# A change to a kernel

A Trainium2 kernel in raw Bass for eight cores. Each change is traced through the code before it is run; then its result is given, and at the end why.

## The inputs

From the reference program:

~~~python
kernel_name = 'mk_prb_d1_jaxref_1024_f09f45'
~~~

The reference program's inputs, by name, type and shape, before any split over the cores:

~~~text
L0_attn_hidden_states: float32 [4, 4096, 1024]
L0_attn_Wq: float32 [1024, 1024]
L0_attn_bq: float32 [1024]
L0_attn_Wk: float32 [1024, 1024]
L0_attn_bk: float32 [1024]
L0_attn_Wv: float32 [1024, 1024]
L0_attn_bv: float32 [1024]
L0_ffn_w1: float32 [4096, 1024]
L0_ffn_b1: float32 [4096]
L0_ffn_w2: float32 [1024, 4096]
L0_ffn_b2: float32 [1024]
L0_ffn_gamma: float32 [1024]
L0_ffn_beta: float32 [1024]
~~~

## The kernel

This version passes the check below. Parts that the changes do not touch are left out, as marked.

~~~python
import contextlib
import math
import numpy as np
import ml_dtypes
import concourse.bass as bass
import concourse.mybir as mybir
from concourse.bass_utils import run_bass_kernel_spmd
F32 = mybir.dt.float32
BF16 = mybir.dt.bfloat16
F16 = mybir.dt.float16
F8 = mybir.dt.float8e4
AF = mybir.ActivationFunctionType
ALU = mybir.AluOpType
AX = mybir.AxisListType
BFDT = ml_dtypes.bfloat16
B, S, H = 4, 4096, 1024
HALF = S // 2
FF = 4096
NT_K = S // 128
NT_Q = HALF // 128
SCORE_SCALE = 2.0 / math.sqrt(512.0)
EPS = 1e-5
MAGIC = 1536.0
MAGIC32 = 12582912.0
MV = 0
C0, WV, RW = 4, 5, 6
RIN = 8
RSD = 12
NMR = 16
AMX = 20
SX = 22
MAGP, MAGN = 24, 25
EB = 26
QM = 28
LS = 30
RL = 32
TOT = 34
MW = 36
SW = 38
HM, HA = 40, 42
# ... lines 41 to 43 left out
RQ = 64
ABS_STEP = (1, 1, 2, 2, 2, 2, 2, 1)
def build_nc():
    nc = bass.Bass("TRN2", target_bir_lowering=False, detect_race_conditions=False,
                   dynamic_dma_scratch_size=8192)
    d = {}
    for name, shape, dt in [
            ("x_keys", [S, H], F32),
# ... lines 52 to 58 left out
        d[name] = nc.dram_tensor(name, shape, dt, kind="ExternalInput").ap()
    out_d = nc.dram_tensor("out", [HALF, H], F32, kind="ExternalOutput").ap()
    part_d = nc.dram_tensor("partial", [HALF, H], F32).ap()
    q_d = nc.dram_tensor("q_sp", [NT_Q, 128, H], BF16).ap()
    xq_d = nc.dram_tensor("xq_sp", [NT_Q, 128, H], BF16).ap()
    w1q_d = nc.dram_tensor("w1q_sp", [8, 128, 4096], F8).ap()
    w2q_d = nc.dram_tensor("w2q_sp", [8, 128, 4096], F8).ap()
    def wsrc(k):
        t = d["w1_c"] if k < 32 else d["w2_c"]
        return t[(k % 32) // 4, :, (k % 4) * 1024:(k % 4 + 1) * 1024]
    def wdst(k):
        t = w1q_d if k < 32 else w2q_d
        return t[(k % 32) // 4, :, (k % 4) * 1024:(k % 4 + 1) * 1024]
    with contextlib.ExitStack() as es:
        def sb(stk, name, shape, dt):
            return stk.enter_context(nc.sbuf_tensor(name, shape, dt))
        def sem(name):
            return es.enter_context(nc.semaphore(name))
        big0 = sb(es, "big0", [128, 32768], BF16)
# ... lines 78 to 82 left out
        pb = [es.enter_context(nc.psum_tensor(f"pb{i}", [128, 512], F32)) for i in range(8)]
        def stc(i, n=1):
            return st[:, i:i + n]
        with contextlib.ExitStack() as es_a:
# ... lines 87 to 96 left out
            def stage_k(pi):
                return big0[:, 4096 + pi * 2048:4096 + (pi + 1) * 2048].bitcast(F32)
# ... lines 99 to 136 left out
            with nc.Block("phaseA") as blk:
                @blk.sync
                def _(e):
                    def load_x(t):
                        if t >= 4:
                            e.wait_ge(a_xn, t - 3)
                            if t - 4 < NT_Q:
                                e.wait_ge(a_ln2, t - 3)
                        e.dma_start(out=x[t % 4][:], in_=d["x_keys"][t * 128:(t + 1) * 128, :]).then_inc(a_x[t % 4], 16)
# ... lines 146 to 188 left out
                def _(e):
                    e.memset(stc(MAGP), MAGIC)
                    e.memset(stc(MAGN), -MAGIC).then_inc(a_mag, 1)
                    e.dma_start(out=gamma, in_=d["gamma_bc"]).then_inc(a_gb, 16)
                    e.dma_start(out=beta, in_=d["beta_bc"]).then_inc(a_gb, 16)
                    e.wait_ge(a_gb, 32)
                    for f in range(NT_Q):
                        e.wait_ge(a_ln2, f + 1)
                        e.tensor_tensor(out=ln2[f % 4], in0=ln2[f % 4], in1=gamma, op=ALU.mult).then_inc(a_gm, 1)
                        e.wait_ge(a_gm, f + 1)
                        e.tensor_tensor(out=ln2[f % 4], in0=ln2[f % 4], in1=beta, op=ALU.add).then_inc(a_bt, 1)
                @blk.tensor
                def _(e):
                    k = 0
                    def product(n, j, wsb, cast):
                        nonlocal k
                        g, pi = n // 4, 2 * (n % 4) + j
                        bank = pb[k % 4]
                        if k >= 4:
                            e.wait_ge(a_ev, k - 3)
                        if g == 0:
                            e.wait_ge(cast, pi + 1)
                        if n % 4 == 0:
                            e.wait_ge(a_xnT, 4 * g + 4)
                        for dj in range(8):
                            mm = e.matmul(bank[:], wsb[:, pi * 1024 + dj * 128:pi * 1024 + (dj + 1) * 128],
                                          xnT[g % 2][:, dj * 512:(dj + 1) * 512], start=(dj == 0), stop=(dj == 7))
                        mm.then_inc(a_mm, 1)
                        k += 1
                    def xn_transposes(t):
                        e.wait_ge(a_xn, t + 1)
                        if t >= 2:
                            e.wait_ge(a_xnT, t - 1)
                        dst = pb[4 + t % 2].bitcast(BF16)
                        for j in range(8):
                            tr = e.transpose(dst[:, j * 128:(j + 1) * 128],
                                             big1[:, t * 1024 + j * 128:t * 1024 + (j + 1) * 128], identb[:])
                        tr.then_inc(a_trx, 1)
                    def xq_transposes(f):
                        e.wait_ge(a_qz, f + 1)
                        if f >= 2:
                            e.wait_ge(a_xqT, f - 1)
                        dst = pb[6 + f % 2].bitcast(F16)
                        for j in range(8):
                            tr = e.transpose(dst[:, j * 128:(j + 1) * 128], xqf[f % 3][:, j * 128:(j + 1) * 128],
                                             identh[:])
                        tr.then_inc(a_trq, 1)
                    e.wait_ge(a_c, 64)
                    for t in range(4):
                        xn_transposes(t)
                    for n in range(32):
                        product(n, 0, wk, a_wkc)
                        if n + 4 < NT_K:
                            xn_transposes(n + 4)
                        product(n, 1, wk, a_wkc)
                        if n < 16:
                            product(n, 0, wq, a_wqc)
                            product(n, 1, wq, a_wqc)
                            xq_transposes(n)
# ... lines 248 to 344 left out
                def _(e):
                    for n in range(-5, 32):
                        t = n + 4
                        if 0 <= t < NT_K:
                            g = t // 4
                            e.wait_ge(a_trx, t + 1)
                            if g >= 2 and t % 4 == 0:
                                e.wait_ge(a_mm, bank_no(4 * (g - 1)))
                            e.copy(xnT[g % 2][:].rearrange("p (j f) -> p j f", j=8)[:, :, (t % 4) * 128:(t % 4 + 1) * 128],
                                   pb[4 + t % 2].bitcast(BF16)[:].rearrange("p (j f) -> p j f", j=8)).then_inc(a_xnT, 1)
                        t = n + 5
                        if t < NT_K:
                            p = t % 2
                            own = t < NT_Q
                            w = 2 if own else 1
                            e.wait_ge(a_rin, t + 1)
                            if t >= 2:
                                e.wait_ge(a_nmr, t - 1)
                            e.activation(out=stc(RSD + 2 * p, w), in_=stc(RIN + 2 * p, w), func=AF.Sqrt).then_inc(a_rsd, 1)
                            e.wait_ge(a_nmr, t + 1)
                            if t == 8:
                                e.wait_ge(a_wqc, 8)
                            if t == 24:
                                e.wait_ge(a_mm, 64)
                            e.activation(out=big1[:, t * 1024:(t + 1) * 1024], in_=x[t % 4][:], func=AF.Identity,
                                         scale=stc(RSD + 2 * p), bias=stc(NMR + 2 * p)).then_inc(a_xn, 1)
                            if own:
                                if t >= 4:
                                    e.wait_ge(a_qz, t - 3)
                                e.activation(out=ln2[t % 4], in_=x[t % 4][:], func=AF.Identity,
                                             scale=stc(RSD + 2 * p + 1), bias=stc(NMR + 2 * p + 1)).then_inc(a_ln2, 1)
                        f = n + 2
                        if 0 <= f < NT_Q:
                            if f == 0:
                                e.wait_ge(a_mag, 1)
                            if f >= 3:
                                e.wait_ge(a_trq, f - 2)
                            e.wait_ge(a_sx, f + 1)
                            e.activation(out=xqf[f % 3][:], in_=ln2[f % 4], func=AF.Identity, scale=stc(SX + f % 2),
                                         bias=stc(MAGP)).then_inc(a_qz, 1)
                        if 0 <= n < NT_Q:
                            e.wait_ge(a_trq, n + 1)
                            if n >= 2:
                                e.wait_ge(a_xsp[n % 2], 16 * (n // 2))
                            e.activation(out=xqT[n % 2][:], in_=pb[6 + n % 2].bitcast(F16)[:], func=AF.Identity,
                                         bias=stc(MAGN)).then_inc(a_xqT, 1)
        with contextlib.ExitStack() as es_b:
            wv = sb(es_b, "wv", [128, 8192], BF16)
            fb = sb(es_b, "fb", [128, 4096], F32)
            pr = sb(es_b, "pr", [128, 4096], BF16)
            pt = sb(es_b, "pt", [128, 4096], BF16)
            ob = sb(es_b, "ob", [128, H], BF16)
            obT = sb(es_b, "obT", [128, H], BF16)
            xr = [sb(es_b, f"xr{i}", [128, H], F32) for i in range(2)]
            bb = sb(es_b, "bb", [128, H], F32)
            stg = sb(es_b, "stg", [128, 4096], F32)
            onesf = sb(es_b, "onesf", [128, 128], F32)
            wsum = sb(es_b, "wsum", [128, 64], F32)
            mx8 = sb(es_b, "mx8", [128, 8], F32)
            lp = [sb(es_b, f"lp{i}", [128, 8], F32) for i in range(2)]
            prh = pr.bitcast(F16)
            wst = [stg[:, i * 1024:(i + 1) * 1024] for i in range(3)]
            wob = stg[:, 3072:3584].bitcast(BF16)
            wof = [stg[:, 3584 + i * 256:3584 + (i + 1) * 256].bitcast(F8) for i in range(2)]
            w1s = [big0[:, c * 4096:c * 4096 + 2048].bitcast(F8) for c in range(8)]
            w2s = [big1[:, c * 4096:c * 4096 + 2048].bitcast(F8) for c in range(8)]
            FB, OB, VB = pb[0:4], pb[4:6], pb[6:8]
            p_bb = sem("p_bias_loaded")
            p_bbs = sem("p_bias_summed")
            p_one = sem("p_ones_set")
            p_in = [sem(f"p_tile_loaded{i}") for i in range(2)]
            p_x = [sem(f"p_residual_loaded{i}") for i in range(2)]
            p_xa = sem("p_residual_biased")
            p_st = [sem(f"p_residual_stored{i}") for i in range(2)]
            p_ws = [sem(f"p_stage_loaded{i}") for i in range(3)]
            p_wvc = sem("p_wv_cast")
            p_abA = sem("p_abs_summed_act")
            p_abV = sem("p_abs_summed_dve")
# ... lines 423 to 428 left out
            p_sp = [sem(f"p_w_spilled{i}") for i in range(2)]
            p_w1 = [sem(f"p_w1_loaded{i}") for i in range(8)]
            p_w2 = [sem(f"p_w2_loaded{i}") for i in range(8)]
            p_b1 = sem("p_b1_loaded")
            p_f = sem("p_front_bank_done")
            p_fev = sem("p_front_bank_evicted")
            p_ge = sem("p_gelu_done")
# ... lines 436 to 450 left out
            p_od = sem("p_ffn_out_made")
            def abs_chunks(i, c):
                if not 1 <= i <= 5:
                    return []
                k0 = 13 * (i - 1) + sum(ABS_STEP[:c])
                return [k for k in range(k0, k0 + ABS_STEP[c]) if k < 64]
            def quant_chunk(i, c):
                return 8 * (i - 6) + c if 6 <= i <= 13 else None
            with nc.Block("pipeline") as blk:
                @blk.sync
                def _(e):
                    def stage(u):
                        if u >= 3:
                            v = u - 3
                            if v < 8:
                                e.wait_ge(p_wvc, v + 1)
                            elif v < 72:
                                k = v - 8
                                if k % 2:
                                    e.wait_ge(p_abV, k // 2 + 1)
                                else:
                                    e.wait_ge(p_abA, k // 2 + 1)
                            else:
                                e.wait_ge(p_q2, v - 71)
                        src = d["wv_c"][u] if u < 8 else wsrc((u - 8) % 64)
                        e.dma_start(out=wst[u % 3], in_=src).then_inc(p_ws[u % 3], 16)
                    def spill(k):
                        e.wait_ge(p_wq, k + 1)
                        e.dma_start(out=wdst(k), in_=wof[k % 2]).then_inc(p_sp[k % 2], 16)
                    def follow(i, c):
                        for k in abs_chunks(i, c):
                            stage(8 + k + 3)
                        k = quant_chunk(i, c)
                        if k is not None:
                            if k + 3 < 64:
                                stage(72 + k + 3)
                            spill(k)
                    for u in range(11):
                        stage(u)
                    for i in range(17):
                        if i == 16:
                            for c in range(8):
                                e.wait_ge(p_pv, 8 * 15 + c + 1)
                                e.dma_start(out=w2s[c], in_=w2q_d[c]).then_inc(p_w2[c], 16)
                        for c in range(8):
                            follow(i, c)
                        if i == 14:
                            e.wait_ge(p_sp[0], 16 * 32)
                            e.wait_ge(p_sp[1], 16 * 32)
                            for c in range(8):
                                e.wait_ge(p_f, 8 * 15 + c + 1)
                                e.dma_start(out=w1s[c], in_=w1q_d[c]).then_inc(p_w1[c], 16)
                                if c == 0:
                                    e.dma_start(out=stg[:], in_=d["b1_bc"]).then_inc(p_b1, 16)
                @blk.gpsimd
                def _(e):
                    def load_x(t):
                        e.dma_start(out=xr[t % 2][:], in_=d["x_keys"][t * 128:(t + 1) * 128, :]).then_inc(p_x[t % 2], 16)
                    def bias_x(t):
                        e.wait_ge(p_x[t % 2], 16 * (t // 2 + 1))
                        e.tensor_tensor(out=xr[t % 2][:], in0=xr[t % 2][:], in1=bb[:], op=ALU.add).then_inc(p_xa, 1)
                    e.memset(onesf[:], 1.0).then_inc(p_one, 1)
                    e.dma_start(out=bb[:], in_=d["bv_bc"]).then_inc(p_bb, 16)
                    e.dma_start(out=xr[0][:], in_=d["b2_bc"]).then_inc(p_bb, 16)
                    for u in range(8):
                        e.wait_ge(p_ws[u % 3], 16 * (u // 3 + 1))
                        e.tensor_copy(wv[:, u * 1024:(u + 1) * 1024], wst[u % 3]).then_inc(p_wvc, 1)
                    e.wait_ge(p_bb, 32)
                    e.tensor_tensor(out=bb[:], in0=bb[:], in1=xr[0][:], op=ALU.add).then_inc(p_bbs, 1)
                    e.wait_ge(p_bbs, 1)
                    load_x(0)
                    load_x(1)
                    bias_x(0)
                    bias_x(1)
                    for i in range(33):
                        if i + 2 < 32:
                            t = i + 2
                            e.wait_ge(p_f, 8 * i + 8)
                            src = q_d[t] if t < 16 else xq_d[t - 16]
                            e.dma_start(out=tin[t % 2][:], in_=src).then_inc(p_in[t % 2], 16)
                        if 17 <= i:
                            j = i - 17
                            e.wait_ge(p_od, 2 * j + 2)
                            e.dma_start(out=out_d[j * 128:(j + 1) * 128, :], in_=xr[j % 2][:]).then_inc(p_st[j % 2], 16)
                        if 16 <= i < 32:
                            j = i - 16
                            e.wait_ge(p_st[j % 2], 16 * (8 + j // 2))
                            if j == 0:
                                e.wait_ge(p_st[0], 16 * 8)
                            e.dma_start(out=xr[j % 2][:], in_=part_d[j * 128:(j + 1) * 128, :]).then_inc(p_x[j % 2], 16)
                        if 1 <= i <= 16:
                            t = i - 1
                            e.wait_ge(p_wev, 2 * t + 2)
                            e.dma_start(out=part_d[t * 128:(t + 1) * 128, :], in_=xr[t % 2][:]).then_inc(p_st[t % 2], 16)
                            if t + 2 < 16:
                                e.wait_ge(p_st[t % 2], 16 * (t // 2 + 1))
                                load_x(t + 2)
                                bias_x(t + 2)
                    e.wait_ge(p_st[0], 16 * 16)
                    e.wait_ge(p_st[1], 16 * 16)
                @blk.tensor
                def _(e):
                    def front(t, c):
                        k = 8 * t + c
                        if k >= 4:
                            e.wait_ge(p_fev, k - 3)
                        if c == 0 and t >= 2:
                            e.wait_ge(p_in[t % 2], 16 * (t // 2))
                        if t == 16:
                            e.wait_ge(p_w1[c], 16)
                        for j in range(8):
                            mm = e.matmul(FB[k % 4][:], tin[t % 2][:, j * 128:(j + 1) * 128],
                                          (big0[:, c * 4096 + j * 512:c * 4096 + (j + 1) * 512] if t < 16
                                           else w1s[c][:, j * 512:(j + 1) * 512]),
                                          start=(j == 0), stop=(j == 7))
                        mm.then_inc(p_f, 1)
                    def second(t, c):
                        e.wait_ge(p_tr[c], 16 * (t + 1))
                        if c == 0 and 1 <= t <= 16:
                            e.wait_ge(p_oa, 2 * t)
                        if c == 0 and t > 16:
                            e.wait_ge(p_od, 2 * (t - 16))
                        if t == 16:
                            e.wait_ge(p_w2[c], 16)
                        for s in range(4):
                            for h in range(2):
                                mm = e.matmul(OB[h][:], pt[:, c * 512 + s * 128:c * 512 + (s + 1) * 128],
                                              (big1[:, c * 4096 + s * 1024 + h * 512:c * 4096 + s * 1024 + (h + 1) * 512]
                                               if t < 16 else w2s[c][:, s * 1024 + h * 512:s * 1024 + (h + 1) * 512]),
                                              start=(c == 0 and s == 0), stop=(c == 7 and s == 3))
                        mm.then_inc(p_pv, 1)
                    def out_transposes(t):
                        e.wait_ge(p_oa, 2 * t + 2)
# ... lines 584 to 589 left out
                    def out_product(t):
                        e.wait_ge(p_ot, t + 1)
                        if t == 0:
                            e.wait_ge(p_wvc, 8)
                        for h in range(2):
                            for j in range(8):
# ... lines 596 to 599 left out
                    for i in range(-1, 32):
# ... lines 601 to 613 left out
                        if 1 <= i <= 16:
                            if i == 6:
                                e.wait_ge(p_mw, 3)
                            out_product(i - 1)
                        for c in range(8):
# ... lines 619 to 623 left out
                def _(e):
# ... lines 625 to 627 left out
                    def score_evict(t, c):
                        k = 8 * t + c
                        e.wait_ge(p_f, k + 1)
                        if t:
                            e.wait_ge(p_ex, k - 7)
                        if c == 0 and t:
                            e.wait_ge(p_sm, nm)
                        e.tensor_scalar(out=fb[:, c * 512:(c + 1) * 512], in0=FB[k % 4][:], scalar1=1.0, scalar2=-3.0e38,
                                        op0=ALU.mult, op1=ALU.max, accum_out=mx8[:, c:c + 1]).then_inc(p_fev, 1)
                    def row_max(t):
                        nonlocal nm
                        e.wait_ge(p_fev, 8 * t + 8)
                        e.reduce_max(stc(QM), mx8[:], axis=AX.X).then_inc(p_sm, 1)
                        e.wait_ge(p_sm, nm + 1)
                        e.tensor_scalar(out=stc(EB + t % 2), in0=stc(QM), scalar1=-SCORE_SCALE, scalar2=None,
                                        op0=ALU.mult).then_inc(p_eb, 1)
                        nm += 1
                    def hidden_evict(t, c):
                        k = 8 * t + c
                        e.wait_ge(p_f, k + 1)
                        if t == 16:
                            e.wait_ge(p_ex, k - 7)
                        else:
                            e.wait_ge(p_qz, k - 135)
                        if t == 16 and c == 0:
                            e.wait_ge(p_b1, 16)
                            e.wait_ge(p_mw, 3)
                        e.scalar_tensor_tensor(out=fb[:, c * 512:(c + 1) * 512], in0=FB[k % 4][:],
                                               scalar=stc(RQ + t - 16), in1=stg[:, c * 512:(c + 1) * 512], op0=ALU.mult,
                                               op1=ALU.add).then_inc(p_fev, 1)
                    def hidden_max(t, c):
                        nonlocal nh
                        e.wait_ge(p_ge, 8 * (t - 16) + c + 1)
                        if c == 0 and nh:
                            e.wait_ge(p_hm, nh)
                        e.reduce_max(mx8[:, c:c + 1], fb[:, c * 512:(c + 1) * 512], axis=AX.X,
                                     apply_absolute_value=True).then_inc(p_hm, 1)
                        nh += 1
                    def hidden_scale(t):
                        nonlocal nh
                        p = t % 2
                        e.wait_ge(p_hm, nh)
                        e.reduce_max(stc(HM), mx8[:], axis=AX.X).then_inc(p_hm, 1)
                        e.wait_ge(p_hm, nh + 1)
                        e.tensor_scalar(out=stc(HA), in0=stc(HM), scalar1=EPS, scalar2=1.0 / 127.0, op0=ALU.max,
                                        op1=ALU.mult).then_inc(p_hm, 1)
                        e.wait_ge(p_hm, nh + 2)
                        e.reciprocal(stc(SX2 + p), stc(HA)).then_inc(p_sx, 1)
                        e.tensor_tensor(out=stc(SC2 + p), in0=stc(HA), in1=stc(MW + 1), op=ALU.mult).then_inc(p_hm, 1)
                        nh += 3
                    def centre(t, c):
                        e.wait_ge(p_qz, 8 * (t - 16) + c + 1)
                        e.tensor_scalar(out=pr[:, c * 512:(c + 1) * 512], in0=prh[:, c * 512:(c + 1) * 512],
                                        scalar1=-MAGIC, scalar2=None, op0=ALU.add).then_inc(p_ce, 1)
                    def softmax_sum(t):
                        nonlocal nl
                        e.wait_ge(p_ex, 8 * t + 8)
                        e.reduce_sum(stc(LS), lp[t % 2][:], axis=AX.X).then_inc(p_l, 1)
                        e.wait_ge(p_l, nl + 1)
                        e.reciprocal(stc(RL + t % 2), stc(LS)).then_inc(p_l, 1)
                        nl += 2
                    def abs_sum(k):
                        u = 8 + k
                        e.wait_ge(p_ws[u % 3], 16 * (u // 3 + 1))
                        e.reduce_sum(wsum[:, k:k + 1], wst[u % 3], axis=AX.X, apply_absolute_value=True).then_inc(p_abV, 1)
                    def quantize(k):
                        u = 72 + k
                        e.wait_ge(p_ws[u % 3], 16 * (u // 3 + 1))
                        e.tensor_scalar(out=wst[u % 3], in0=wst[u % 3], scalar1=stc(SW + (k >= 32)), scalar2=MAGIC32,
                                        op0=ALU.mult, op1=ALU.add).then_inc(p_q1, 1)
                        e.wait_ge(p_q1, k + 1)
                        if k:
                            e.wait_ge(p_wq, k)
                        e.tensor_scalar(out=wob, in0=wst[u % 3], scalar1=-MAGIC32, scalar2=-1.0,
                                        op0=ALU.add, op1=ALU.max).then_inc(p_q2, 1)
                        e.wait_ge(p_q2, k + 1)
                        if k >= 2:
                            e.wait_ge(p_sp[k % 2], 16 * (k // 2))
                        e.tensor_scalar(out=wof[k % 2], in0=wob, scalar1=1.0, scalar2=None,
                                        op0=ALU.min, saturate=False).then_inc(p_wq, 1)
                    for i in range(-1, 32):
                        if i >= 17:
                            t = i - 1
                            j = t - 16
                            e.wait_ge(p_x[j % 2], 16 * (8 + j // 2 + 1))
                            e.wait_ge(p_hm, nh)
                            e.wait_ge(p_pv, 8 * t + 8)
                            for h in range(2):
                                e.scalar_tensor_tensor(out=xr[j % 2][:, h * 512:(h + 1) * 512], in0=OB[h][:],
                                                       scalar=stc(SC2 + t % 2), in1=xr[j % 2][:, h * 512:(h + 1) * 512],
                                                       op0=ALU.mult, op1=ALU.add).then_inc(p_od, 1)
                        if i >= 16:
                            centre(i, 0)
                            centre(i, 1)
                        for c in range(8):
                            if c == 3:
                                if 1 <= i <= 16:
                                    t = i - 1
                                    e.wait_ge(p_xa, t + 1)
                                    for h in range(2):
                                        e.wait_ge(p_wvm, 2 * t + h + 1)
                                        e.tensor_tensor(out=xr[t % 2][:, h * 512:(h + 1) * 512], in0=VB[h][:],
                                                        in1=xr[t % 2][:, h * 512:(h + 1) * 512],
                                                        op=ALU.add).then_inc(p_wev, 1)
                            if i + 1 < 16:
                                score_evict(i + 1, c)
# ... lines 734 to 740 left out
                            if c == 0:
                                if i == 6:
                                    e.wait_ge(p_abA, 32)
                                    e.wait_ge(p_abV, 32)
                                    e.reduce_sum(stc(TOT, 2), wsum[:].rearrange("p (a k) -> p a k", a=2),
                                                 axis=AX.X).then_inc(p_tot, 1)
                                    e.wait_ge(p_bc, 1)
                                    e.tensor_scalar(out=stc(MW, 2), in0=VB[0][:, 0:2], scalar1=1.0 / (float(H) * FF),
                                                    scalar2=EPS, op0=ALU.mult, op1=ALU.max).then_inc(p_mw, 1)
                                    e.wait_ge(p_mw, 1)
                                    e.reciprocal(stc(SW, 2), stc(MW, 2)).then_inc(p_mw, 1)
                                    e.tensor_scalar(out=stc(RQ, 16), in0=stc(A127, 16), scalar1=stc(MW), scalar2=None,
                                                    op0=ALU.mult).then_inc(p_mw, 1)
                                    e.wait_ge(p_mw, 3)
                            if c == 1:
                                if 1 <= i <= 16:
# ... lines 757 to 769 left out
                            for k in abs_chunks(i, c):
                                if k % 2:
                                    abs_sum(k)
                            k = quant_chunk(i, c)
                            if k is not None:
                                quantize(k)
                    e.wait_ge(p_x[1], 16 * 16)
                    e.wait_ge(p_hm, nh)
                    e.wait_ge(p_pv, 8 * 32)
                    for h in range(2):
                        e.scalar_tensor_tensor(out=xr[1][:, h * 512:(h + 1) * 512], in0=OB[h][:], scalar=stc(SC2 + 1),
                                               in1=xr[1][:, h * 512:(h + 1) * 512], op0=ALU.mult,
                                               op1=ALU.add).then_inc(p_od, 1)
                @blk.scalar
                def _(e):
                    def exp(t, c):
                        e.wait_ge(p_eb, t + 1)
                        if c == 0 and t >= 2:
                            e.wait_ge(p_l, 2 * (t - 1))
                        if t:
                            e.wait_ge(p_tr[c], 16 * t)
                        e.activation(out=pr[:, c * 512:(c + 1) * 512], in_=fb[:, c * 512:(c + 1) * 512], func=AF.Exp,
                                     scale=SCORE_SCALE, bias=stc(EB + t % 2),
                                     accum_out=lp[t % 2][:, c:c + 1]).then_inc(p_ex, 1)
                    def out_evict(t):
                        e.wait_ge(p_l, 2 * t + 2)
                        e.wait_ge(p_pv, 8 * t + 8)
                        if t:
                            e.wait_ge(p_otr, t)
                        for h in range(2):
                            e.activation(out=ob[:, h * 512:(h + 1) * 512], in_=OB[h][:], func=AF.Identity,
                                         scale=stc(RL + t % 2)).then_inc(p_oa, 1)
                    def quant(t, c):
                        e.wait_ge(p_sx, t - 15)
                        e.wait_ge(p_tr[c], 16 * t)
                        e.activation(out=prh[:, c * 512:(c + 1) * 512], in_=fb[:, c * 512:(c + 1) * 512], func=AF.Identity,
                                     scale=stc(SX2 + t % 2), bias=stc(MAGP)).then_inc(p_qz, 1)
                    def gelu(t, c):
                        e.wait_ge(p_fev, 8 * t + c + 1)
                        e.activation(out=fb[:, c * 512:(c + 1) * 512], in_=fb[:, c * 512:(c + 1) * 512],
                                     func=AF.Gelu).then_inc(p_ge, 1)
                    def abs_sum(k):
                        u = 8 + k
                        e.wait_ge(p_ws[u % 3], 16 * (u // 3 + 1))
                        if k:
                            e.wait_ge(p_abA, k // 2)
                        e.activation(out=wob, in_=wst[u % 3], func=AF.Abs,
                                     accum_out=wsum[:, k:k + 1]).then_inc(p_abA, 1)
                    def transpose(t, c):
                        if t < 16:
                            e.wait_ge(p_ex, 8 * t + c + 1)
                        else:
                            e.wait_ge(p_ce, 8 * (t - 16) + c + 1)
                        if t:
                            e.wait_ge(p_pv, 8 * (t - 1) + c + 1)
                        e.dma_start_transpose(
                            out=pt[:, c * 512:(c + 1) * 512].rearrange("p (s q) -> p s q", s=4),
                            in_=pr[:, c * 512:(c + 1) * 512]).then_inc(p_tr[c], 16)
                    for i in range(32):
                        if i < 16:
                            exp(i, 0)
                            for c in range(1, 8):
                                exp(i, c)
                                transpose(i, c - 1)
                            transpose(i, 7)
                            if i:
                                out_evict(i - 1)
                            for c in range(8):
                                if i == 15:
                                    gelu(16, c)
# ... lines 840 to 842 left out
                        else:
                            for c in range(4):
                                quant(i, c)
                            if i == 16:
                                out_evict(15)
                            transpose(i, 0)
                            transpose(i, 1)
                            for c in range(8):
                                if c < 2:
                                    quant(i, 2 * c + 4)
                                    quant(i, 2 * c + 5)
                                if i + 1 < 32:
                                    gelu(i + 1, c)
                                if c < 6:
                                    transpose(i, c + 2)
    return nc
_NC_CACHE = []
def kernel(**inputs):
    X = np.ascontiguousarray(np.asarray(inputs["L0_attn_hidden_states"],
# ... lines 862 to 876 left out
    def feature_chunks(w):
        return np.ascontiguousarray(w.T[:, perm].reshape(8, 128, 8, 128).transpose(2, 1, 0, 3).reshape(8, 128, H))
# ... lines 879 to 915 left out
~~~

## The check

Each version is built for the chip and then run in the instruction-level simulator with its race detector on. The run must end, and the outputs must be finite and agree with the reference within bounds. A version can fail by a data race, a semaphore race, a deadlock, NaN or inf, wrong values, a read of memory that it has not written, or a refusal by the build. The simulator fills memory that was never written with NaN and refuses most reads of bytes that still belong to an earlier tile.

## Change 1, to the kernel above

~~~diff
--- before.py
+++ after.py
@@ -45,7 +45,7 @@
 ABS_STEP = (1, 1, 2, 2, 2, 2, 2, 1)
 def build_nc():
     nc = bass.Bass("TRN2", target_bir_lowering=False, detect_race_conditions=False,
-                   dynamic_dma_scratch_size=8192)
+                   dynamic_dma_scratch_size=4096)
     d = {}
     for name, shape, dt in [
             ("x_keys", [S, H], F32),
@@ -397,15 +397,15 @@
             obT = sb(es_b, "obT", [128, H], BF16)
             xr = [sb(es_b, f"xr{i}", [128, H], F32) for i in range(2)]
             bb = sb(es_b, "bb", [128, H], F32)
-            stg = sb(es_b, "stg", [128, 4096], F32)
+            stg = sb(es_b, "stg", [128, 5120], F32)
             onesf = sb(es_b, "onesf", [128, 128], F32)
             wsum = sb(es_b, "wsum", [128, 64], F32)
             mx8 = sb(es_b, "mx8", [128, 8], F32)
             lp = [sb(es_b, f"lp{i}", [128, 8], F32) for i in range(2)]
             prh = pr.bitcast(F16)
-            wst = [stg[:, i * 1024:(i + 1) * 1024] for i in range(3)]
-            wob = stg[:, 3072:3584].bitcast(BF16)
-            wof = [stg[:, 3584 + i * 256:3584 + (i + 1) * 256].bitcast(F8) for i in range(2)]
+            wst = [stg[:, i * 1024:(i + 1) * 1024] for i in range(4)]
+            wob = stg[:, 4096:4608].bitcast(BF16)
+            wof = [stg[:, 4608 + i * 256:4608 + (i + 1) * 256].bitcast(F8) for i in range(2)]
             w1s = [big0[:, c * 4096:c * 4096 + 2048].bitcast(F8) for c in range(8)]
             w2s = [big1[:, c * 4096:c * 4096 + 2048].bitcast(F8) for c in range(8)]
             FB, OB, VB = pb[0:4], pb[4:6], pb[6:8]
@@ -416,7 +416,7 @@
             p_x = [sem(f"p_residual_loaded{i}") for i in range(2)]
             p_xa = sem("p_residual_biased")
             p_st = [sem(f"p_residual_stored{i}") for i in range(2)]
-            p_ws = [sem(f"p_stage_loaded{i}") for i in range(3)]
+            p_ws = [sem(f"p_stage_loaded{i}") for i in range(4)]
             p_wvc = sem("p_wv_cast")
             p_abA = sem("p_abs_summed_act")
             p_abV = sem("p_abs_summed_dve")
@@ -454,90 +454,53 @@
                     return []
                 k0 = 13 * (i - 1) + sum(ABS_STEP[:c])
                 return [k for k in range(k0, k0 + ABS_STEP[c]) if k < 64]
-            def quant_chunk(i, c):
-                return 8 * (i - 6) + c if 6 <= i <= 13 else None
             with nc.Block("pipeline") as blk:
                 @blk.sync
                 def _(e):
-                    def stage(u):
-                        if u >= 3:
-                            v = u - 3
-                            if v < 8:
-                                e.wait_ge(p_wvc, v + 1)
-                            elif v < 72:
-                                k = v - 8
-                                if k % 2:
-                                    e.wait_ge(p_abV, k // 2 + 1)
-                                else:
-                                    e.wait_ge(p_abA, k // 2 + 1)
-                            else:
-                                e.wait_ge(p_q2, v - 71)
-                        src = d["wv_c"][u] if u < 8 else wsrc((u - 8) % 64)
-                        e.dma_start(out=wst[u % 3], in_=src).then_inc(p_ws[u % 3], 16)
-                    def spill(k):
-                        e.wait_ge(p_wq, k + 1)
-                        e.dma_start(out=wdst(k), in_=wof[k % 2]).then_inc(p_sp[k % 2], 16)
-                    def follow(i, c):
-                        for k in abs_chunks(i, c):
-                            stage(8 + k + 3)
-                        k = quant_chunk(i, c)
-                        if k is not None:
-                            if k + 3 < 64:
-                                stage(72 + k + 3)
-                            spill(k)
-                    for u in range(11):
-                        stage(u)
-                    for i in range(17):
-                        if i == 16:
-                            for c in range(8):
-                                e.wait_ge(p_pv, 8 * 15 + c + 1)
-                                e.dma_start(out=w2s[c], in_=w2q_d[c]).then_inc(p_w2[c], 16)
-                        for c in range(8):
-                            follow(i, c)
-                        if i == 14:
-                            e.wait_ge(p_sp[0], 16 * 32)
-                            e.wait_ge(p_sp[1], 16 * 32)
-                            for c in range(8):
-                                e.wait_ge(p_f, 8 * 15 + c + 1)
-                                e.dma_start(out=w1s[c], in_=w1q_d[c]).then_inc(p_w1[c], 16)
-                                if c == 0:
-                                    e.dma_start(out=stg[:], in_=d["b1_bc"]).then_inc(p_b1, 16)
-                @blk.gpsimd
-                def _(e):
+                    def transpose(t, c):
+                        if t < 16:
+                            e.wait_ge(p_ex, 8 * t + c + 1)
+                        else:
+                            e.wait_ge(p_ce, 8 * (t - 16) + c + 1)
+                        if t:
+                            e.wait_ge(p_pv, 8 * (t - 1) + c + 1)
+                        e.dma_start_transpose(
+                            out=pt[:, c * 512:(c + 1) * 512].rearrange("p (s q) -> p s q", s=4),
+                            in_=pr[:, c * 512:(c + 1) * 512]).then_inc(p_tr[c], 16)
                     def load_x(t):
                         e.dma_start(out=xr[t % 2][:], in_=d["x_keys"][t * 128:(t + 1) * 128, :]).then_inc(p_x[t % 2], 16)
-                    def bias_x(t):
-                        e.wait_ge(p_x[t % 2], 16 * (t // 2 + 1))
-                        e.tensor_tensor(out=xr[t % 2][:], in0=xr[t % 2][:], in1=bb[:], op=ALU.add).then_inc(p_xa, 1)
-                    e.memset(onesf[:], 1.0).then_inc(p_one, 1)
                     e.dma_start(out=bb[:], in_=d["bv_bc"]).then_inc(p_bb, 16)
                     e.dma_start(out=xr[0][:], in_=d["b2_bc"]).then_inc(p_bb, 16)
-                    for u in range(8):
-                        e.wait_ge(p_ws[u % 3], 16 * (u // 3 + 1))
-                        e.tensor_copy(wv[:, u * 1024:(u + 1) * 1024], wst[u % 3]).then_inc(p_wvc, 1)
-                    e.wait_ge(p_bb, 32)
-                    e.tensor_tensor(out=bb[:], in0=bb[:], in1=xr[0][:], op=ALU.add).then_inc(p_bbs, 1)
+                    load_x(1)
                     e.wait_ge(p_bbs, 1)
                     load_x(0)
-                    load_x(1)
-                    bias_x(0)
-                    bias_x(1)
                     for i in range(33):
                         if i + 2 < 32:
                             t = i + 2
                             e.wait_ge(p_f, 8 * i + 8)
                             src = q_d[t] if t < 16 else xq_d[t - 16]
                             e.dma_start(out=tin[t % 2][:], in_=src).then_inc(p_in[t % 2], 16)
+                        if i == 16:
+                            for c in range(7):
+                                e.wait_ge(p_pv, 8 * 15 + c + 1)
+                                e.dma_start(out=w2s[c], in_=w2q_d[c]).then_inc(p_w2[c], 16)
+                        if i < 32:
+                            transpose(i, 0)
+                            if i == 16:
+                                e.wait_ge(p_pv, 8 * 15 + 8)
+                                e.dma_start(out=w2s[7], in_=w2q_d[7]).then_inc(p_w2[7], 16)
+                            for c in range(1, 8):
+                                transpose(i, c)
                         if 17 <= i:
                             j = i - 17
                             e.wait_ge(p_od, 2 * j + 2)
                             e.dma_start(out=out_d[j * 128:(j + 1) * 128, :], in_=xr[j % 2][:]).then_inc(p_st[j % 2], 16)
-                        if 16 <= i < 32:
-                            j = i - 16
-                            e.wait_ge(p_st[j % 2], 16 * (8 + j // 2))
-                            if j == 0:
-                                e.wait_ge(p_st[0], 16 * 8)
-                            e.dma_start(out=xr[j % 2][:], in_=part_d[j * 128:(j + 1) * 128, :]).then_inc(p_x[j % 2], 16)
+                        if i == 14:
+                            e.wait_ge(p_sp[0], 16 * 16)
+                            e.wait_ge(p_sp[1], 16 * 16)
+                            for c in range(8):
+                                e.wait_ge(p_f, 8 * 15 + c + 1)
+                                e.dma_start(out=w1s[c], in_=w1q_d[c]).then_inc(p_w1[c], 16)
                         if 1 <= i <= 16:
                             t = i - 1
                             e.wait_ge(p_wev, 2 * t + 2)
@@ -545,9 +508,55 @@
                             if t + 2 < 16:
                                 e.wait_ge(p_st[t % 2], 16 * (t // 2 + 1))
                                 load_x(t + 2)
-                                bias_x(t + 2)
+                        if i == 15:
+                            e.wait_ge(p_sp[0], 16 * 32)
+                            e.wait_ge(p_sp[1], 16 * 32)
+                            e.dma_start(out=stg[:, 0:4096], in_=d["b1_bc"]).then_inc(p_b1, 16)
+                        if 16 <= i < 32:
+                            j = i - 16
+                            e.wait_ge(p_st[j % 2], 16 * (8 + j // 2))
+                            if j == 0:
+                                e.wait_ge(p_st[0], 16 * 8)
+                            e.dma_start(out=xr[j % 2][:], in_=part_d[j * 128:(j + 1) * 128, :]).then_inc(p_x[j % 2], 16)
                     e.wait_ge(p_st[0], 16 * 16)
                     e.wait_ge(p_st[1], 16 * 16)
+                @blk.gpsimd
+                def _(e):
+                    def stage(u):
+                        src = d["wv_c"][u] if u < 8 else wsrc((u - 8) % 64)
+                        e.dma_start(out=wst[u % 4], in_=src).then_inc(p_ws[u % 4], 16)
+                    for u in range(4):
+                        stage(u)
+                    e.memset(onesf[:], 1.0).then_inc(p_one, 1)
+                    for u in range(8):
+                        e.wait_ge(p_ws[u % 4], 16 * (u // 4 + 1))
+                        e.tensor_copy(wv[:, u * 1024:(u + 1) * 1024], wst[u % 4]).then_inc(p_wvc, 1)
+                        e.wait_ge(p_wvc, u + 1)
+                        stage(u + 4)
+                    for k in range(64):
+                        if k % 2:
+                            e.wait_ge(p_abV, k // 2 + 1)
+                        else:
+                            e.wait_ge(p_abA, k // 2 + 1)
+                        stage(8 + k + 4)
+                    e.wait_ge(p_mw, 3)
+                    for k in range(64):
+                        u = 72 + k
+                        e.wait_ge(p_ws[u % 4], 16 * (u // 4 + 1))
+                        e.tensor_scalar(out=wst[u % 4], in0=wst[u % 4], scalar1=stc(SW + (k >= 32)), scalar2=MAGIC32,
+                                        op0=ALU.mult, op1=ALU.add).then_inc(p_q1, 1)
+                        e.wait_ge(p_q1, k + 1)
+                        e.tensor_scalar(out=wob, in0=wst[u % 4], scalar1=-MAGIC32, scalar2=1.0,
+                                        op0=ALU.add, op1=ALU.mult).then_inc(p_q2, 1)
+                        e.wait_ge(p_q2, k + 1)
+                        if k + 4 < 64:
+                            stage(u + 4)
+                        if k >= 2:
+                            e.wait_ge(p_sp[k % 2], 16 * (k // 2))
+                        e.tensor_scalar(out=wof[k % 2], in0=wob, scalar1=1.0, scalar2=-1.0,
+                                        op0=ALU.min, op1=ALU.max, saturate=False).then_inc(p_wq, 1)
+                        e.wait_ge(p_wq, k + 1)
+                        e.dma_start(out=wdst(k), in_=wof[k % 2]).then_inc(p_sp[k % 2], 16)
                 @blk.tensor
                 def _(e):
                     def front(t, c):
@@ -688,24 +697,14 @@
                         nl += 2
                     def abs_sum(k):
                         u = 8 + k
-                        e.wait_ge(p_ws[u % 3], 16 * (u // 3 + 1))
-                        e.reduce_sum(wsum[:, k:k + 1], wst[u % 3], axis=AX.X, apply_absolute_value=True).then_inc(p_abV, 1)
-                    def quantize(k):
-                        u = 72 + k
-                        e.wait_ge(p_ws[u % 3], 16 * (u // 3 + 1))
-                        e.tensor_scalar(out=wst[u % 3], in0=wst[u % 3], scalar1=stc(SW + (k >= 32)), scalar2=MAGIC32,
-                                        op0=ALU.mult, op1=ALU.add).then_inc(p_q1, 1)
-                        e.wait_ge(p_q1, k + 1)
-                        if k:
-                            e.wait_ge(p_wq, k)
-                        e.tensor_scalar(out=wob, in0=wst[u % 3], scalar1=-MAGIC32, scalar2=-1.0,
-                                        op0=ALU.add, op1=ALU.max).then_inc(p_q2, 1)
-                        e.wait_ge(p_q2, k + 1)
-                        if k >= 2:
-                            e.wait_ge(p_sp[k % 2], 16 * (k // 2))
-                        e.tensor_scalar(out=wof[k % 2], in0=wob, scalar1=1.0, scalar2=None,
-                                        op0=ALU.min, saturate=False).then_inc(p_wq, 1)
+                        e.wait_ge(p_ws[u % 4], 16 * (u // 4 + 1))
+                        e.reduce_sum(wsum[:, k:k + 1], wst[u % 4], axis=AX.X, apply_absolute_value=True).then_inc(p_abV, 1)
+                    e.wait_ge(p_bb, 32)
+                    e.tensor_tensor(out=bb[:], in0=bb[:], in1=xr[0][:], op=ALU.add).then_inc(p_bbs, 1)
                     for i in range(-1, 32):
+                        if i >= 16:
+                            centre(i, 0)
+                            centre(i, 1)
                         if i >= 17:
                             t = i - 1
                             j = t - 16
@@ -716,10 +715,15 @@
                                 e.scalar_tensor_tensor(out=xr[j % 2][:, h * 512:(h + 1) * 512], in0=OB[h][:],
                                                        scalar=stc(SC2 + t % 2), in1=xr[j % 2][:, h * 512:(h + 1) * 512],
                                                        op0=ALU.mult, op1=ALU.add).then_inc(p_od, 1)
-                        if i >= 16:
-                            centre(i, 0)
-                            centre(i, 1)
                         for c in range(8):
+                            if c == 2:
+                                if 1 <= i <= 16:
+                                    t = i - 1
+                                    e.wait_ge(p_x[t % 2], 16 * (t // 2 + 1))
+                                    if t == 0:
+                                        e.wait_ge(p_bbs, 1)
+                                    e.tensor_tensor(out=xr[t % 2][:], in0=xr[t % 2][:], in1=bb[:],
+                                                    op=ALU.add).then_inc(p_xa, 1)
                             if c == 3:
                                 if 1 <= i <= 16:
                                     t = i - 1
@@ -770,9 +774,6 @@
                             for k in abs_chunks(i, c):
                                 if k % 2:
                                     abs_sum(k)
-                            k = quant_chunk(i, c)
-                            if k is not None:
-                                quantize(k)
                     e.wait_ge(p_x[1], 16 * 16)
                     e.wait_ge(p_hm, nh)
                     e.wait_ge(p_pv, 8 * 32)
@@ -810,30 +811,17 @@
                                      func=AF.Gelu).then_inc(p_ge, 1)
                     def abs_sum(k):
                         u = 8 + k
-                        e.wait_ge(p_ws[u % 3], 16 * (u // 3 + 1))
+                        e.wait_ge(p_ws[u % 4], 16 * (u // 4 + 1))
                         if k:
                             e.wait_ge(p_abA, k // 2)
-                        e.activation(out=wob, in_=wst[u % 3], func=AF.Abs,
+                        e.activation(out=wob, in_=wst[u % 4], func=AF.Abs,
                                      accum_out=wsum[:, k:k + 1]).then_inc(p_abA, 1)
-                    def transpose(t, c):
-                        if t < 16:
-                            e.wait_ge(p_ex, 8 * t + c + 1)
-                        else:
-                            e.wait_ge(p_ce, 8 * (t - 16) + c + 1)
-                        if t:
-                            e.wait_ge(p_pv, 8 * (t - 1) + c + 1)
-                        e.dma_start_transpose(
-                            out=pt[:, c * 512:(c + 1) * 512].rearrange("p (s q) -> p s q", s=4),
-                            in_=pr[:, c * 512:(c + 1) * 512]).then_inc(p_tr[c], 16)
                     for i in range(32):
                         if i < 16:
-                            exp(i, 0)
-                            for c in range(1, 8):
+                            for c in range(8):
                                 exp(i, c)
-                                transpose(i, c - 1)
-                            transpose(i, 7)
-                            if i:
-                                out_evict(i - 1)
+                                if i and c == 4:
+                                    out_evict(i - 1)
                             for c in range(8):
                                 if i == 15:
                                     gelu(16, c)
@@ -845,16 +833,12 @@
                                 quant(i, c)
                             if i == 16:
                                 out_evict(15)
-                            transpose(i, 0)
-                            transpose(i, 1)
                             for c in range(8):
                                 if c < 2:
                                     quant(i, 2 * c + 4)
                                     quant(i, 2 * c + 5)
                                 if i + 1 < 32:
                                     gelu(i + 1, c)
-                                if c < 6:
-                                    transpose(i, c + 2)
     return nc
 _NC_CACHE = []
 def kernel(**inputs):
~~~

### Trace

1. The hunks in order.
 - `dynamic_dma_scratch_size` goes from 8192 to 4096.
 - `stg` grows from 4096 to 5120 fp32; `wst` has 4 slots; `wob` is at 4096:4608 and `wof` at 4608:5120; `p_ws` has 4 semaphores.
 - `quant_chunk` goes. The sync queue loses staging and spilling, and takes transposes, `xr` loads and stores, `tin` loads, w1/w2 loads and the `b1` load.
 - GpSimd takes staging, the wv cast, quantization and spilling.
 - VectorE loses `quantize`, gains the `bb` sum and the residual bias at `c == 2`, and does `centre` before the output add.
 - ScalarE loses its transposes, and `out_evict(i - 1)` moves into the exp loop at `c == 4`.

2. Space. `stg` grows by 1024 × 4 = 4096 bytes per partition and the scratch shrinks by 8192 − 4096 = 4096. The two cancel. `wof` ends at 4608 + 512 = 5120, exactly the tile's end. The Trainium skill does not say how small a descriptor ring may be for one 128-row DMA.

3. Do the four stage slots get overwritten early? Chunk u uses slot u % 4. In the cast loop, u = 0 waits `p_ws[0]` ≥ 16, copies, waits `p_wvc` ≥ 1 and stages 4; u = 7 stages 11. In the sum loop, k = 0 waits `p_abA` ≥ 1 and stages 12 into slot 0, the slot of u = 8; k = 63 waits `p_abV` ≥ 32 and stages 75 into slot 3, that of u = 71. In the quantize loop, k = 0 has u = 72, slot 0, and stages 76 after `p_q2` ≥ 1; the last is k = 59, staging 135. Every overwrite follows its reader, and each slot has one DMA in flight, so a full count of 16 belongs to that DMA.

4. Do `wob` and `wof` conflict? ScalarE's `abs_sum` writes `wob`; GpSimd has itself waited `p_abA` ≥ 32 at k = 62 before its first write. At k it reads `wob` after `p_q2` ≥ k + 1, and its next write follows `p_wq` ≥ k + 1. `wof[k % 2]` is rewritten only after `p_sp[k % 2]` ≥ 16·(k // 2), with k = 2 needing 16. These are closed. SW is written before `p_mw` reaches 3, which GpSimd waits for. All operands of its `tensor_scalar` lie in SBUF.

5. Residual tiles. `bb` and `xr[0]` load under `p_bb`; VectorE waits 32, the full sum of both, then adds and raises `p_bbs`; `load_x(0)` waits for that. `load_x(1)` goes to `xr[1]`, which the sum does not touch. The bias for t waits `p_x[t % 2]` ≥ 16·(t // 2 + 1), and the VB add waits `p_xa` ≥ t + 1. The load of t + 2 follows the store's `p_st`. This is ordered.

6. w1 reload. At i = 14 the sync queue waits `p_sp[0]` and `p_sp[1]` ≥ 256, sixteen spills each, hence k = 0..31, all of w1. Each `w1s[c]` then waits `p_f` ≥ 120 + c + 1, the last score read of that chunk. VectorE must evict up to score (15, 3) for that, which needs nothing that sync issues later in i = 14. The w2 loads at i = 16 follow the 16·32 waits at i = 15.

7. Does the one in-order sync queue ever wait on something that needs its own later entry? For a middle trip, i = 5: the `tin` load waits `p_f` ≥ 48, transposes (5, c) wait `p_ex` and `p_pv` of tile 4, the store of t = 4 waits `p_wev` ≥ 10, and `load_x(6)` follows. VectorE raises `p_wev` to 10 at i = 5, c = 3; its bias needs the load of t = 4, issued at sync i = 3. `out_evict(4)` sits after exp (5, 4), whose `p_tr` comes from transposes (4, 4). No cycle there.

8. The `b1` load needs the same test. Previously it was issued on sync at i = 14, right after `w1s[0]`, and that queue held no wait on `p_wev`. Now the order at i = 15 is:
 - the `tin` load and transposes (15, 0..7);
 - `if 1 <= i <= 16:` with t = 14, `e.wait_ge(p_wev, 2 * t + 2)`, that is 30;
 - only then `if i == 15:`, the two `p_sp` waits and `e.dma_start(out=stg[:, 0:4096], in_=d["b1_bc"]).then_inc(p_b1, 16)`.
 So the `b1` load is issued only after `p_wev` reaches 30.

9. Who raises `p_wev` to 30? VectorE in `if c == 3: if 1 <= i <= 16: t = i - 1`, two increments per t. After t = 13 it is 28; t = 14 is done at i = 15, c = 3. That is the only place.

10. What does VectorE do at i = 15 before c = 3? `if i + 1 < 16: score_evict(i + 1, c)` is false, as i + 1 is 16. The lines that follow (734 to 740) are left out, so the call of `hidden_evict` is not printed. Printed lines still place it:
 - `front(16, c)` shares the banks and the k count of `front`, with `p_fev` ≥ k − 3.
 - `hidden_evict` at t = 16 waits `p_ex` ≥ k − 7, so chunk c of tile 15's exp must be finished.
 - ScalarE calls `gelu(16, c)` in its i = 15 trip, one per c.
 - VectorE opens i = 16 with `centre(16, 0)`, which needs `quant(16, 0)`, thus `p_sx` ≥ 1 from `hidden_scale(16)`, after all eight evicts and maxima of tile 16.
 The evicts of tile 16 therefore fall in trip i = 15, one per c in the place of `score_evict`, beginning at c = 0.

11. `hidden_evict(16, 0)` has `if t == 16 and c == 0: e.wait_ge(p_b1, 16)`. VectorE at i = 15, c = 0 waits for `p_b1`; sync issues that load only after `p_wev` ≥ 30; VectorE raises that at c = 3 of the same trip, behind its own wait. The vector queue is strict FIFO by the Trainium skill's account of engine queues, so it cannot pass. Is `p_b1` raised anywhere else? No other printed line increments it. The cycle holds on every schedule.

12. Remaining places. The `centre` move changes only order on VectorE. The moved `out_evict` keeps its `p_l`, `p_pv` and `p_otr` waits; `ob` is free after `p_otr` ≥ t. At i = 16 the seven w2 waits on `p_pv` need transposes (15, c), issued at i = 15. Nothing fails earlier.

13. Weighing. Staging, quantization buffers and residual tiles are all ordered. The fault met is the circular wait between sync and VectorE over `p_b1` and `p_wev` at i = 15; it is certain once `hidden_evict(16, 0)` comes before c = 3, which rests partly on lines not printed. The forecast is a hang.

Verdict before the run: it deadlocks (chance of passing: 14 in 100).

### Result

The version deadlocked.

~~~text
DeadlockException: Deadlock detected!
simulate(): machine quiescent with 5 timeline(s) still parked — deadlock:
  Core 0: DVE waits for SP, SP waits for DVE.
  Core 0: DVE is stuck at I-10660 (EventSemaphore, just before kernel.py:664): p_b1_loaded (Sem192) is 0 and must be >= 16. SP I-3506 (DMACopy, kernel.py:514) would add 16, but comes 4 instructions after I-3502, where SP is stuck.
  Core 0: SP is stuck at I-3502 (EventSemaphore, just before kernel.py:507): p_wv_bank_evicted (Sem217) is 28 and must be >= 30. DVE I-10680 (TensorTensor, kernel.py:733) would add 1, but comes 20 instructions after I-10660, where DVE is stuck; 3 more instructions would add to it.
  Core 0: ACT is stuck at I-12348 (EventSemaphore, just before kernel.py:810): p_front_bank_evicted (Sem194) is 128 and must be >= 129. DVE I-10662 (TensorScalarPtr, kernel.py:664) would add 1, but comes 2 instructions after I-10660, where DVE is stuck; 127 more instructions would add to it.
  Core 0: PE is stuck at I-7488 (EventSemaphore, just before kernel.py:605): p_attention_outT_evicted (Sem215) is 14 and must be >= 15. DVE I-10670 (TensorCopy, kernel.py:765) would add 1, but comes 10 instructions after I-10660, where DVE is stuck; 1 more instruction would add to it.
  Core 0: PL is stuck at I-13007 (EventSemaphore, just after kernel.py:559): barrier_Pool_Activation_PE_DVE_SP_gather (Sem96) is 0 and must be >= 4. ACT I-12998 (Drain, just after kernel.py:806) would add 1, but comes 646 instructions after I-12348, where ACT is stuck; 3 more instructions would add to it.
~~~

## Trying a fix

Steps 8 to 11 found this fault: DVE is stuck on `p_b1_loaded` 0 of 16, and SP on `p_wv_bank_evicted` 28 of 30, four instructions before the load. The repair must issue the `b1` load before that wait, yet after both `p_sp` waits, which protect `stg`.

~~~diff
--- before.py
+++ after.py
@@ -502,4 +502,8 @@
                                 e.wait_ge(p_f, 8 * 15 + c + 1)
                                 e.dma_start(out=w1s[c], in_=w1q_d[c]).then_inc(p_w1[c], 16)
+                        if i == 15:
+                            e.wait_ge(p_sp[0], 16 * 32)
+                            e.wait_ge(p_sp[1], 16 * 32)
+                            e.dma_start(out=stg[:, 0:4096], in_=d["b1_bc"]).then_inc(p_b1, 16)
                         if 1 <= i <= 16:
                             t = i - 1
@@ -509,8 +513,4 @@
                                 e.wait_ge(p_st[t % 2], 16 * (t // 2 + 1))
                                 load_x(t + 2)
-                        if i == 15:
-                            e.wait_ge(p_sp[0], 16 * 32)
-                            e.wait_ge(p_sp[1], 16 * 32)
-                            e.dma_start(out=stg[:, 0:4096], in_=d["b1_bc"]).then_inc(p_b1, 16)
                         if 16 <= i < 32:
                             j = i - 16
~~~

The message shows GpSimd at its closing barrier, so all 64 spills are issued and both `p_sp` waits can reach 512 without VectorE's trip 15. The load then precedes the wait for 30, and `stg` is still free of stage readers. No space or count changes. The risk is a race or a second circular wait in the trips from 16 on, which the first run never reached; the printed waits there appear ordered, so passing is likely. Chance of passing: 87 in 100.

The patched version passed the check.

The run confirms that issuing the `b1` load before the wait on `p_wev` ends the hang, with no further fault; the patched version was not run on a chip. The patch cures the circle. It gives up the store of t = 14 ahead of the two `p_sp` waits. "The repair must issue the `b1` load before that wait" is too strong: GpSimd's queue could issue the load after its last spill, with no regard to where sync waits.

## Why change 1 failed

The rule, from the code and the message, is that an in-order queue cannot reach an increment behind its own wait while that wait is unmet. In the passing kernel the `b1` load was issued on sync at i = 14, and the `p_wev` wait was on GpSimd's queue, so neither stood behind the other. The waits are real semaphores, so a chip would hang too; no chip run is shown.

The trace in hindsight. The forecast was right. Step 11 decided it, on the order found in steps 8 to 10, and these hold. Step 1 is wrong on two points that the forecast did not rest on: sync already issued the w1, w2 and `b1` loads, and GpSimd already did the wv cast; the change only moves them within their queues.

Step 10 rested on left-out lines (734 to 740) for the call of `hidden_evict`. The message settles it: DVE waits for `p_b1` 20 instructions before I-10680. The patched version passed with the load merely moved ahead of the `p_wev` wait, which agrees with steps 3 to 7: no second fault was hidden behind the hang.

Step 2's doubt about the ring size played no part: the version built, the message has PL parked at a barrier just after its last spill, so GpSimd had issued all its DMAs with the smaller scratch, and the patched version keeps that scratch.

To carry over. When loads and stores of several engines are merged onto one in-order queue, list for each load or store what the queue waits for before issuing it, and check that the engine meant to satisfy that wait is not itself waiting, directly or through other queues, for this entry.
